# Explicit dependency tokens for the Newton inverse-square-root helper in a fused pre-norm attention and int8 FFN kernel

A Trainium2 kernel in raw Bass for eight cores, reviewed for correctness before it was run.

## The reference

~~~python
import numpy as np
import jax
import jax.numpy as jnp
def _softmax(x, axis=-1):
    return jax.nn.softmax(x, axis=axis)
def _gelu(x):
    return jax.nn.gelu(x, approximate=True)
def _silu(x):
    return jax.nn.silu(x)
def _sigmoid(x):
    return jax.nn.sigmoid(x)
def _layernorm(x, axis=-1, eps=1e-5):
    m = jnp.mean(x, axis=axis, keepdims=True)
    v = jnp.var(x, axis=axis, keepdims=True)
    return (x - m) / jnp.sqrt(v + eps)
def _scatter_add(tgt, idx, src, axis=0):
    return tgt.at[idx].add(src)
def _segment_sum(src, seg, n):
    return jax.ops.segment_sum(src, seg, n)
kernel_name = 'mk_seq_preln_d1_jaxref_2048_50e964'
def setup_inputs(seed: int = 0):
    np.random.seed(seed)
    _w = jnp.asarray
    def _L0_attn_setup():
        import jax, jax.numpy as jnp
        import numpy as np
        EPS = 1e-06
        def rms_norm(x, weight):
            xf = x.astype(jnp.float32)
            normed = xf * jax.lax.rsqrt(jnp.mean(xf * xf, axis=-1, keepdims=True) + EPS)
            return normed.astype(x.dtype) * weight
        B, S, E = (2, 4096, 2048)
        H, D, M = (16, 128, 1024)
        key = jax.random.key(seed)
        ks = jax.random.split(key, 8)
        std = 0.02
        return {'query_input': jax.random.normal(ks[0], (B, S, E), dtype=jnp.float32), 'W_in': jax.random.normal(ks[1], (H * D, E), dtype=jnp.float32) * std, 'W_q': jax.random.normal(ks[2], (D, D), dtype=jnp.float32) * std, 'W_k': jax.random.normal(ks[3], (D, D), dtype=jnp.float32) * std, 'W_v': jax.random.normal(ks[4], (D, D), dtype=jnp.float32) * std, 'stored_patterns': jax.random.normal(ks[5], (H, M, D), dtype=jnp.float32) * std, 'norm_query_w': jnp.ones((E,), dtype=jnp.float32), 'norm_retrieved_w': jnp.ones((H * D,), dtype=jnp.float32), 'beta': jnp.asarray(1.0, dtype=jnp.float32)}
    _L0_attn_in = _L0_attn_setup()
    def _L0_ffn_setup():
        import jax, jax.numpy as jnp
        import numpy as np
        HIDDEN = 2048
        INTER = 8192
        B, S = (4, 1024)
        def _qmatmul(x, w_int8, scale):
            y = jnp.einsum('bsh,ho->bso', x, w_int8.astype(x.dtype))
            return y * scale
        key = jax.random.key(seed)
        ks = jax.random.split(key, 7)
        x = jax.random.normal(ks[0], (B, S, HIDDEN), dtype=jnp.float32)
        w_gate = jax.random.randint(ks[1], (HIDDEN, INTER), -128, 128, dtype=jnp.int32).astype(jnp.int8)
        w_up = jax.random.randint(ks[2], (HIDDEN, INTER), -128, 128, dtype=jnp.int32).astype(jnp.int8)
        w_down = jax.random.randint(ks[3], (INTER, HIDDEN), -128, 128, dtype=jnp.int32).astype(jnp.int8)
        s_gate = jax.random.uniform(ks[4], (INTER,), dtype=jnp.float32) * 0.02 + 0.001
        s_up = jax.random.uniform(ks[5], (INTER,), dtype=jnp.float32) * 0.02 + 0.001
        s_down = jax.random.uniform(ks[6], (HIDDEN,), dtype=jnp.float32) * 0.02 + 0.001
        return {'x': x, 'w_gate': w_gate, 'w_up': w_up, 'w_down': w_down, 's_gate': s_gate, 's_up': s_up, 's_down': s_down}
    _L0_ffn_in = _L0_ffn_setup()
    _d = {
        "L0_attn_query_input": _L0_attn_in["query_input"],
        "L0_attn_W_in": _L0_attn_in["W_in"],
        "L0_attn_W_q": _L0_attn_in["W_q"],
        "L0_attn_W_k": _L0_attn_in["W_k"],
        "L0_attn_W_v": _L0_attn_in["W_v"],
        "L0_attn_stored_patterns": _L0_attn_in["stored_patterns"],
        "L0_attn_norm_query_w": _L0_attn_in["norm_query_w"],
        "L0_attn_norm_retrieved_w": _L0_attn_in["norm_retrieved_w"],
        "L0_attn_beta": _L0_attn_in["beta"],
        "L0_ffn_w_gate": _L0_ffn_in["w_gate"],
        "L0_ffn_w_up": _L0_ffn_in["w_up"],
        "L0_ffn_w_down": _L0_ffn_in["w_down"],
        "L0_ffn_s_gate": _L0_ffn_in["s_gate"],
        "L0_ffn_s_up": _L0_ffn_in["s_up"],
        "L0_ffn_s_down": _L0_ffn_in["s_down"],
    }
    _x0 = _d["L0_attn_query_input"]
    _d["L0_attn_query_input"] = jax.random.normal(jax.random.fold_in(jax.random.key(seed), 1), (2, 4096, 2048), dtype=_x0.dtype)
    del _x0
    return _d
def reference(L0_attn_query_input, L0_attn_W_in, L0_attn_W_q, L0_attn_W_k, L0_attn_W_v, L0_attn_stored_patterns, L0_attn_norm_query_w, L0_attn_norm_retrieved_w, L0_attn_beta, L0_ffn_w_gate, L0_ffn_w_up, L0_ffn_w_down, L0_ffn_s_gate, L0_ffn_s_up, L0_ffn_s_down):
    def _L0_attn_ref(query_input, W_in, W_q, W_k, W_v, stored_patterns, norm_query_w, norm_retrieved_w, beta):
        import jax, jax.numpy as jnp
        import numpy as np
        EPS = 1e-06
        def rms_norm(x, weight):
            xf = x.astype(jnp.float32)
            normed = xf * jax.lax.rsqrt(jnp.mean(xf * xf, axis=-1, keepdims=True) + EPS)
            return normed.astype(x.dtype) * weight
        B, S, E = query_input.shape
        H, M, D = stored_patterns.shape
        normed_q = rms_norm(query_input, norm_query_w)
        proj = normed_q @ W_in.T
        q = proj.reshape(B, S, H, D) @ W_q.T
        k = stored_patterns @ W_k.T
        v = stored_patterns @ W_v.T
        b = jax.nn.sigmoid(beta)
        scores = jnp.einsum('bshd,hmd->bhsm', q * b, k)
        probs = jax.nn.softmax(scores, axis=-1)
        attn_out = jnp.einsum('bhsm,hmd->bshd', probs, v)
        attn_flat = attn_out.reshape(B, S, H * D)
        retrieved = rms_norm(attn_flat, norm_retrieved_w)
        return retrieved + query_input
    def _L0_ffn_ref(x, w_gate, w_up, w_down, s_gate, s_up, s_down):
        import jax, jax.numpy as jnp
        import numpy as np
        HIDDEN = 2048
        INTER = 8192
        B, S = (4, 1024)
        def _qmatmul(x, w_int8, scale):
            y = jnp.einsum('bsh,ho->bso', x, w_int8.astype(x.dtype))
            return y * scale
        gate = jax.nn.silu(_qmatmul(x, w_gate, s_gate))
        up = _qmatmul(x, w_up, s_up)
        fuse = gate * up
        return _qmatmul(fuse, w_down, s_down)
    x = L0_attn_query_input
    x = x + _L0_attn_ref(_layernorm(x, axis=-1), L0_attn_W_in, L0_attn_W_q, L0_attn_W_k, L0_attn_W_v, L0_attn_stored_patterns, L0_attn_norm_query_w, L0_attn_norm_retrieved_w, L0_attn_beta)
    x = x + _L0_ffn_ref(_layernorm(x, axis=-1), L0_ffn_w_gate, L0_ffn_w_up, L0_ffn_w_down, L0_ffn_s_gate, L0_ffn_s_up, L0_ffn_s_down)
    return x
~~~

## The kernel before

This version failed with a data race:

~~~text
RaceCondition: Single-core race (core 0)
READ(u1_s) without proper synchronization with prior op WRITE(u1_s) which is DVE instruction #71, but this READ is only synchronized with DVE instructions through #70.
Prior Instruction I-9814 : DVE TensorScalarPtr out=[dt.float32@u1_s_set+10:[[16, 128], [1, 1]]] in=[dt.float32@mv1_s_set+11:[[16, 128], [1, 1]], 0.00001] op0=AluOpType.add reverse0=False op1=AluOpType.bypass reverse1=False apply_transpose=False is_tensor_scalar_addr=False is_scalar_tensor_tensor=False is_tensor_tensor_scan=False negate_second_output=False 
Current Instruction I-9818 : DVE TensorScalarPtr out=[dt.int32@nwi_s_set:[[8, 128], [1, 4]]] in=[dt.int32@u1_s_set+8:[[16, 128], [1, 4]], 1] op0=AluOpType.logical_shift_right reverse0=False op1=AluOpType.bypass reverse1=False apply_transpose=False is_tensor_scalar_addr=False is_scalar_tensor_tensor=False is_tensor_tensor_scan=False negate_second_output=False  update:S[dve]++1
~~~

~~~python
import numpy as np
import ml_dtypes
from contextlib import ExitStack
import concourse.bass as bass
import concourse.mybir as mybir
from concourse.bass_utils import run_bass_kernel_spmd
F32 = mybir.dt.float32
BF16 = mybir.dt.bfloat16
I8 = mybir.dt.int8
I32 = mybir.dt.int32
U8 = mybir.dt.uint8
AF = mybir.ActivationFunctionType
ALU = mybir.AluOpType
NCORE = 8
T = 1024
NT = 8
HT = 512
E = 2048
EC = 16
H = 16
D = 128
M = 1024
MC = 8
II = 8192
IC = 64
NQ = 4
EPS_LN = 1e-5
EPS_RMS = 1e-6
O_KT = 0
O_V = 32768
VW = 130
O_ET = 66048
O_PJ = 82432
O_A = 84480
O_NS = 117248
O_PAT = 125440
O_FUSE = 0
O_NQT = 131072
O_X = 163840
O_T3 = 180224
O_WR = 184320
O_W = 192512
ARENA = 208896
A_ONLY = 8
N_HALF = 9
class Lane:
    def __init__(self, sem):
        self.sem = sem
        self.n = 0
        self.ops = []
        self.seen = {}
    def wait(self, *toks):
        for tok in toks:
            if tok is None:
                continue
            sem, val = tok
            if self.seen.get(id(sem), 0) >= val:
                continue
            self.seen[id(sem)] = val
            self.ops.append(lambda En, s=sem, v=val: En.wait_ge(s, v))
    def do(self, fn, *toks):
        self.wait(*toks)
        self.ops.append(fn)
    def tick(self, fn, *toks):
        self.wait(*toks)
        self.n += 1
        self.ops.append(lambda En, fn=fn, s=self.sem: fn(En).then_inc(s, 1))
        return (self.sem, self.n)
class Slot:
    def __init__(self, sem):
        self.sem = sem
        self.n = 0
    def dma(self, lane, dst, src, *toks):
        lane.wait(*toks)
        self.n += 16
        lane.ops.append(lambda En, d=dst, s=src, h=self.sem: En.dma_start(out=d, in_=s).then_inc(h, 16))
        return (self.sem, self.n)
def _build_nc():
    nc = bass.Bass("TRN2", target_bir_lowering=False)
    def din(name, shape, dt):
        return nc.dram_tensor(name, shape, dt, kind="ExternalInput").ap()
    x_d = din("x", [NT, 128, E], F32)
    win_d = din("winT", [H, 128, E], F32)
    wq_d = din("wq", [128, 128], F32)
    wk_d = din("wk", [128, 128], F32)
    wvT_d = din("wvT", [128, 128], F32)
    patT_d = din("patT", [H, 128, M], F32)
    nqw_d = din("nqw", [128, EC], F32)
    wr_d = din("wr", [128, E], F32)
    sd_d = din("sd", [128, E], F32)
    sgc_d = din("sgc", [128, IC], F32)
    suc_d = din("suc", [128, IC], F32)
    beta_d = din("beta", [128, 1], F32)
    wg_d = din("wg", [IC, 128, E], I8)
    wu_d = din("wu", [IC, 128, E], I8)
    wd_d = din("wd", [NQ, 16, 128, E], I8)
    id_d = din("ident", [128, 128], BF16)
    out_d = nc.dram_tensor("out", [NT, 128, E], F32, kind="ExternalOutput").ap()
    x1sp_d = nc.dram_tensor("x1sp", [NT, 128, E], F32, kind="ExternalOutput").ap()
    ctx = ExitStack()
    with ctx:
        def sb(name, cols, dt):
            return ctx.enter_context(nc.sbuf_tensor(name, [128, cols], dt))
        AR = sb("arena", ARENA, U8)
        ARb = AR.bitcast(BF16)
        ARf = AR.bitcast(F32)
        ident = sb("ident_s", 128, BF16)
        wq = sb("wq_s", 128, BF16)
        wk = sb("wk_s", 128, BF16)
        wvT = sb("wvT_s", 128, BF16)
        gm = sb("gm_s", 128, BF16)
        nqw = sb("nqw_s", EC, F32)
        sgc = sb("sgc_s", IC, F32)
        suc = sb("suc_s", IC, F32)
        beta = sb("beta_s", 1, F32)
        bsig = sb("bsig_s", 1, F32)
        rs = sb("rs_s", NT * H, F32)
        bns = sb("bns_s", 4 * 24, F32)
        mv1 = sb("mv1_s", NT * 2, F32)
        u1 = sb("u1_s", NT * 2, F32)
        r1 = sb("r1_s", NT * 2, F32)
        c1 = sb("c1_s", NT * 4, F32)
        ssq = sb("ssq_s", NT, F32)
        rq = sb("rq_s", NT, F32)
        mv2 = sb("mv2_s", NT * 2, F32)
        r2 = sb("r2_s", NT, F32)
        n2 = sb("n2_s", NT, F32)
        nwa = sb("nwa_s", 8, F32)
        nwb = sb("nwb_s", 8, F32)
        nwi = sb("nwi_s", 8, I32)
        def bv(off, n):
            return ARb[:, off // 2: off // 2 + n]
        def fv(off, n):
            return ARf[:, off // 4: off // 4 + n]
        PS = ctx.enter_context(nc.psum_tensor("PS", [128, 4096], F32))
        PSb = PS.bitcast(BF16)
        def sem(name):
            return ctx.enter_context(nc.semaphore(name))
        pe = Lane(sem("pe"))
        act = Lane(sem("act"))
        dve = Lane(sem("dve"))
        pool = Lane(sem("pool"))
        sp = Lane(sem("sp"))
        s_const = Slot(sem("dconst"))
        s_small = Slot(sem("dsmall"))
        s_x = [Slot(sem("dx%d" % i)) for i in range(4)]
        s_w = [Slot(sem("dw%d" % i)) for i in range(4)]
        s_pat = [Slot(sem("dp%d" % i)) for i in range(2)]
        s_wr = Slot(sem("dwr"))
        s_spill = [Slot(sem("dsp%d" % i)) for i in range(NT)]
        s_wd = [Slot(sem("dwd%d" % i)) for i in range(8)]
        s_sd = Slot(sem("dsd"))
        s_xr = [Slot(sem("dxr%d" % i)) for i in range(4)]
        s_out = [Slot(sem("dout%d" % i)) for i in range(4)]
        def bank(b, n=512, at=0):
            return PS[:, b * 512 + at: b * 512 + at + n]
        bank_free = [[] for _ in range(8)]
        xb = [fv(O_X, 2048), fv(O_X + 8192, 2048), fv(O_A + 16384, 2048), fv(O_A + 24576, 2048)]
        ns = [bv(O_NS, 2048), bv(O_NS + 4096, 2048)]
        wb = [bv(O_W + i * 4096, 2048) for i in range(4)]
        patb = [bv(O_PAT + i * 2048, 1024) for i in range(2)]
        kT = bv(O_KT, 16384)
        v3 = bv(O_V, H * MC * VW).rearrange("p (g c) -> p g c", c=VW)
        eT = [bv(O_ET + i * 8192, 4096) for i in range(2)]
        pj = [bv(O_PJ + i * 1024, 512) for i in range(2)]
        A = bv(O_A, NT * E)
        A3 = A.rearrange("p (j c) -> p j c", c=E)
        nqT = [bv(O_NQT + hf * 16384, 8192).rearrange("p (ec t) -> p ec t", t=HT) for hf in range(2)]
        x1T = nqT
        t3 = fv(O_T3, 1024)
        wr = fv(O_WR, 2048)
        t_x = [None] * NT
        t_x[0] = s_x[0].dma(sp, xb[0], x_d[0])
        t_x[1] = s_x[1].dma(sp, xb[1], x_d[1])
        for dst, src in ((ident, id_d), (nqw, nqw_d), (beta, beta_d)):
            t_const = s_const.dma(act, dst[:], src)
        for dst, src in ((wk, wk_d), (wq, wq_d), (wvT, wvT_d)):
            t_small = s_small.dma(pool, dst[:], src)
        t_x[2] = s_x[2].dma(sp, xb[2], x_d[2])
        t_x[3] = s_x[3].dma(sp, xb[3], x_d[3])
        for dst, src in ((sgc, sgc_d), (suc, suc_d)):
            t_const = s_const.dma(act, dst[:], src)
        t_bsig = act.tick(lambda En: En.activation(bsig[:], beta[:], AF.Sigmoid), t_const)
        t = pe.tick(lambda En: En.matmul(bank(7, 128), wk[:], wq[:], start=True, stop=True), t_small)
        t_gm = dve.tick(lambda En: En.tensor_scalar(gm[:], bank(7, 128), bsig[:, 0:1], None, ALU.mult),
                        t, t_bsig)
        bank_free[7] = [t_gm]
        t_ones = dve.tick(lambda En: En.memset(v3[:, :, D:VW], 1.0))
        slots = [(0, h) for h in range(A_ONLY)]
        for h in range(A_ONLY, H):
            slots += [(0, h), (1, h)]
        slots += [(1, h) for h in range(A_ONLY)]
        NS = len(slots)
        w_heads = []
        w_index = []
        for hf, h in slots:
            if not w_heads or w_heads[-1] != h:
                w_heads.append(h)
            w_index.append(len(w_heads) - 1)
        e_heads = []
        for hf, h in slots:
            if h not in e_heads:
                e_heads.append(h)
        t_w = {}
        w_done = {}
        t_pat = {}
        pat_done = {}
        def load_w(n):
            if n < len(w_heads) and n not in t_w:
                t_w[n] = s_w[n % 4].dma(pool, wb[n % 4], win_d[w_heads[n]], w_done.get(n - 4))
        def load_pat(n):
            if n < H and n not in t_pat:
                t_pat[n] = s_pat[n % 2].dma(pool, patb[n % 2], patT_d[e_heads[n]], pat_done.get(n - 2))
        load_pat(0)
        load_w(0)
        pool.wait(t_x[3])
        load_pat(1)
        load_w(1)
        load_w(2)
        load_w(3)
        def newton(dst, src, n):
            ya, yb, yi = nwa[:, 0:n], nwb[:, 0:n], nwi[:, 0:n]
            t = dve.tick(lambda En: En.tensor_scalar(yi, src.bitcast(I32), 1, None,
                                                     ALU.logical_shift_right))
            t = dve.tick(lambda En: En.tensor_scalar(dst.bitcast(I32), yi, -1.0, 1597463007.0,
                                                     ALU.mult, ALU.add), t)
            for _ in range(3):
                t = dve.tick(lambda En: En.tensor_tensor(ya, dst, dst, ALU.mult), t)
                t = dve.tick(lambda En: En.scalar_tensor_tensor(yb, ya, -0.5, src, ALU.mult, ALU.mult), t)
                t = dve.tick(lambda En: En.scalar_tensor_tensor(dst, yb, 1.5, dst, ALU.add, ALU.mult), t)
            return t
        def moments(xt, k, mv, *toks):
            st = bns[:, k * 24:(k + 1) * 24]
            dve.wait(*toks)
            for i in range(4):
                t = dve.tick(lambda En, i=i: En.bn_stats(st[:, i * 6:(i + 1) * 6],
                                                         xt[:, i * 512:(i + 1) * 512]))
            return dve.tick(lambda En: En.bn_aggr(mv, st), t)
        t_c1 = [None] * NT
        t_nqs = [None] * NT
        nsfree = [None, None]
        t_nqT = [[], []]
        def ln_in(j):
            u, mv = u1[:, 2 * j:2 * j + 2], mv1[:, 2 * j:2 * j + 2]
            t = moments(xb[j % 4], j % 4, mv, t_x[j])
            dve.do(lambda En: En.tensor_scalar(u[:, 0:1], mv[:, 1:2], EPS_LN, None, ALU.add), t)
            return dve.tick(lambda En: En.tensor_scalar(u[:, 1:2], mv[:, 1:2], 1.0 + EPS_RMS,
                                                        EPS_RMS * EPS_LN, ALU.mult, ALU.add), t)
        def ln_cols(j, t):
            mv, r, c = mv1[:, 2 * j:2 * j + 2], r1[:, 2 * j:2 * j + 2], c1[:, 4 * j:4 * j + 4]
            t_nb = dve.tick(lambda En: En.tensor_scalar(c[:, 0:1], mv[:, 0:1], r[:, 1:2], -1.0,
                                                        ALU.mult, ALU.mult), t)
            dve.do(lambda En: En.tensor_scalar(c[:, 1:2], mv[:, 0:1], r[:, 0:1], -1.0, ALU.mult, ALU.mult))
            t_c1[j] = dve.tick(lambda En: En.tensor_scalar(c[:, 2:3], r[:, 0:1], 1.0, None, ALU.add))
            return t_nb
        def ln_apply(j, t_nb):
            r, c = r1[:, 2 * j:2 * j + 2], c1[:, 4 * j:4 * j + 4]
            t_nqs[j] = act.tick(lambda En: En.activation(ns[j % 2], xb[j % 4], AF.Identity, bias=c[:, 0:1],
                                                         scale=r[:, 1:2]), t_nb, t_x[j], nsfree[j % 2])
        def transposed(b, src, k0, n, *toks):
            pb = PSb[:, b * 1024: b * 1024 + n * 128]
            pe.wait(*bank_free[b], *toks)
            for i in range(n):
                f = lambda En, i=i: En.transpose(pb[:, i * 128:(i + 1) * 128],
                                                 src[:, (k0 + i) * 128:(k0 + i + 1) * 128], ident[:])
                if i < n - 1:
                    pe.do(f)
                else:
                    t = pe.tick(f)
            return pb.rearrange("p (k t) -> p k t", t=128), t
        def nqT_part(j, k0, n, b):
            pb, t = transposed(b, ns[j % 2], k0, n, t_nqs[j], t_const)
            if k0 + n == EC:
                nsfree[j % 2] = t
            hf, o = j // 4, (j % 4) * 128
            w3 = nqw[:, k0:k0 + n].unsqueeze(2).to_broadcast([128, n, 128])
            t = dve.tick(lambda En: En.tensor_tensor(nqT[hf][:, k0:k0 + n, o:o + 128], pb, w3, ALU.mult),
                         t, t_const)
            bank_free[b] = [t]
            t_nqT[hf].append(t)
        for j in range(4):
            u, r = u1[:, 2 * j:2 * j + 2], r1[:, 2 * j:2 * j + 2]
            t = ln_in(j)
            t = dve.tick(lambda En, u=u: En.reciprocal(u, u), t)
            t = act.tick(lambda En, u=u, r=r: En.sqrt(r, u), t)
            t_nb = ln_cols(j, t)
            ln_apply(j, t_nb)
            if j >= 1:
                nqT_part(j - 1, 0, 8, 2 * ((j - 1) % 2))
                nqT_part(j - 1, 8, 8, 2 * ((j - 1) % 2) + 1)
        nqT_part(3, 0, 8, 2)
        nqT_part(3, 8, 8, 3)
        for j in range(4, NT):
            t_x[j] = s_x[j % 4].dma(sp, xb[j % 4], x_d[j], t_nqs[j - 4], t_w[1])
        t_wr = s_wr.dma(sp, wr, wr_d)
        def rows_b():
            for jj in (4, 6):
                for j in (jj, jj + 1):
                    t = ln_in(j)
                    yield
                t = newton(r1[:, 2 * jj:2 * jj + 4], u1[:, 2 * jj:2 * jj + 4], 4)
                for j in (jj, jj + 1):
                    ln_apply(j, ln_cols(j, t))
                yield
                for j in (jj, jj + 1):
                    yield
                    nqT_part(j, 0, 8, 7)
                    yield
                    nqT_part(j, 8, 8, 7)
        t_kT = {}
        t_v = {}
        def kv(n, c, eng, b=7):
            h = e_heads[n]
            pat = patb[n % 2]
            pe.wait(t_pat[n], t_gm, *bank_free[b])
            if c < 2:
                t = pe.tick(lambda En: En.matmul(bank(b), gm[:], pat[:, c * 512:(c + 1) * 512],
                                                 start=True, stop=True))
                dst = kT[:, h * M + c * 512: h * M + (c + 1) * 512]
                src = bank(b)
            else:
                for i in range(4):
                    mc = (c - 2) * 4 + i
                    f = lambda En, i=i, mc=mc: En.matmul(bank(b, 128, i * 128), pat[:, mc * 128:(mc + 1) * 128],
                                                         wvT[:], start=True, stop=True)
                    if i < 3:
                        pe.do(f)
                    else:
                        t = pe.tick(f)
                g = h * MC + (c - 2) * 4
                dst = v3[:, g:g + 4, 0:D]
                src = bank(b).rearrange("p (g d) -> p g d", d=D)
            if c == 3:
                pat_done[n] = t
                load_pat(n + 2)
            if eng is act:
                t = act.tick(lambda En: En.activation(dst, src, AF.Copy), t)
            else:
                t = dve.tick(lambda En: En.tensor_copy(dst, src), t)
            bank_free[b] = [t]
            (t_kT if c < 2 else t_v).setdefault(h, []).append(t)
        t_pj = {}
        def proj(s, k0, k1):
            hf, h = slots[s]
            n = w_index[s]
            if k0 == 0:
                pe.wait(t_w[n], *t_nqT[hf], *bank_free[6])
            w = wb[n % 4]
            for ec in range(k0, k1):
                f = lambda En, ec=ec: En.matmul(bank(6), w[:, ec * 128:(ec + 1) * 128], nqT[hf][:, ec, :],
                                                start=(ec == 0), stop=(ec == EC - 1))
                if ec < EC - 1:
                    pe.do(f)
            if k1 == EC:
                t = pe.tick(f)
                if s + 1 == NS or w_index[s + 1] != n:
                    w_done[n] = t
                    load_w(n + 4)
                t_pj[s] = dve.tick(lambda En: En.tensor_copy(pj[s % 2], bank(6)), t)
                bank_free[6] = [t_pj[s]]
        t_exp = {}
        def scores(s, p):
            hf, h = slots[s]
            b = 2 * (p % 2)
            pe.wait(t_pj[s], t_kT[h][p // 2], *bank_free[b], *bank_free[b + 1])
            for i in range(2):
                mc = 2 * p + i
                f = lambda En, i=i, mc=mc: En.matmul(bank(b + i), kT[:, h * M + mc * 128: h * M + (mc + 1) * 128],
                                                     pj[s % 2], start=True, stop=True)
                if i == 0:
                    pe.do(f)
                else:
                    t = pe.tick(f)
            t = act.tick(lambda En: En.activation(eT[s % 2][:, p * 1024:(p + 1) * 1024], bank(b, 1024), AF.Exp), t)
            bank_free[b] = [t]
            bank_free[b + 1] = [t]
            t_exp[s] = t
        t_A = [None, None]
        def values(s, j):
            hf, h = slots[s]
            b = 4 + j // 2
            o = (j % 2) * 132
            if j % 2 == 0:
                pe.wait(*bank_free[b])
            pe.wait(t_exp[s], *t_v[h], t_ones)
            for mc in range(MC):
                f = lambda En, mc=mc: En.matmul(bank(b, 129, o),
                                                eT[s % 2][:, mc * 512 + j * 128: mc * 512 + (j + 1) * 128],
                                                v3[:, h * MC + mc, 0:129], start=(mc == 0), stop=(mc == MC - 1))
                if mc < MC - 1:
                    pe.do(f)
                else:
                    t = pe.tick(f)
            if j % 2 == 1:
                u3 = bank(b, 264).rearrange("p (j c) -> p j c", c=132)
                j0 = hf * 4 + j - 1
                r = rs[:, h * NT + j0: h * NT + j0 + 2]
                t = dve.tick(lambda En: En.reciprocal(r, u3[:, :, 128]), t)
                t = dve.tick(lambda En: En.tensor_tensor(A3[:, j0:j0 + 2, h * 128:(h + 1) * 128], u3[:, :, 0:128],
                                                         r.unsqueeze(2).to_broadcast([128, 2, 128]), ALU.mult),
                             t, *(t_nqs if hf else t_nqs[:4]))
                bank_free[b] = [t]
                t_A[hf] = t
        t_spill = [None] * NT
        t_x1T = [[], []]
        t_x1n = [None] * NT
        def rows_g(hf, banks):
            js = [hf * 4 + i for i in range(4)]
            j0 = js[0]
            for j in js:
                if j < j0 + 2:
                    t_x[j] = s_x[j % 2].dma(sp, xb[j % 2], x_d[j], t_nqs[NT - 1],
                                            t_spill[j - 2] if j >= 2 else None, t_x1n[j - 2] if j >= 2 else None)
                t_ssq = act.tick(lambda En, j=j: En.activation(ns[j % 2], A3[:, j, :], AF.Square,
                                                               accum_out=ssq[:, j:j + 1]),
                                 t_A[hf], nsfree[j % 2])
                nsfree[j % 2] = t_ssq
                if j % 2 == 1:
                    yield
            q = rq[:, j0:j0 + 4]
            t = dve.tick(lambda En: En.tensor_scalar(ssq[:, j0:j0 + 4], ssq[:, j0:j0 + 4], 1.0 / E, EPS_RMS,
                                                     ALU.mult, ALU.add), t_ssq)
            dve.wait(t)
            t_rq = newton(q, ssq[:, j0:j0 + 4], 4)
            yield
            for jj in (j0, j0 + 2):
                pair = (jj, jj + 1)
                for j in pair:
                    x = xb[j % 2]
                    c = c1[:, 4 * j:4 * j + 4]
                    t = dve.tick(lambda En: En.tensor_scalar(x, x, c[:, 2:3], c[:, 1:2], ALU.mult, ALU.add),
                                 t_x[j], t_c1[j], t_rq)
                    for hh in range(2):
                        cs = slice(hh * 1024, (hh + 1) * 1024)
                        t = dve.tick(lambda En, cs=cs: En.scalar_tensor_tensor(t3, A3[:, j, cs], rq[:, j:j + 1],
                                                                               wr[:, cs], ALU.mult, ALU.mult),
                                     t, t_wr)
                        t = dve.tick(lambda En, cs=cs: En.tensor_tensor(x[:, cs], x[:, cs], t3, ALU.add), t)
                        if hh == 0:
                            yield
                    t_spill[j] = s_spill[j].dma(sp, x1sp_d[j], x, t)
                    yield
                    t = moments(x, j % 4, mv2[:, 2 * j:2 * j + 2], t)
                    yield
                m2 = mv2[:, 2 * jj:2 * jj + 4].rearrange("p (j k) -> p j k", k=2)
                u = u1[:, 2 * jj:2 * jj + 2]
                t = dve.tick(lambda En: En.tensor_scalar(u, m2[:, :, 1], EPS_LN, None, ALU.add), t)
                dve.wait(t)
                t = newton(r2[:, jj:jj + 2], u, 2)
                t = dve.tick(lambda En: En.scalar_tensor_tensor(n2[:, jj:jj + 2], m2[:, :, 0], -1.0,
                                                                r2[:, jj:jj + 2], ALU.mult, ALU.mult), t)
                for j in pair:
                    t_x1n[j] = act.tick(lambda En, j=j: En.activation(ns[j % 2], xb[j % 2], AF.Identity,
                                                                      bias=n2[:, j:j + 1], scale=r2[:, j:j + 1]),
                                        t, nsfree[j % 2])
                    if j + 2 < j0 + 4:
                        t_x[j + 2] = s_x[j % 2].dma(sp, xb[j % 2], x_d[j + 2], t_spill[j], t_x1n[j])
                yield
                for j in pair:
                    yield
                    for k0 in (0, 8):
                        b = banks[(k0 // 8) % len(banks)]
                        pb, t = transposed(b, ns[j % 2], k0, 8, t_x1n[j])
                        if k0 == 8:
                            nsfree[j % 2] = t
                        o = (j % 4) * 128
                        t = dve.tick(lambda En, k0=k0, pb=pb, o=o: En.tensor_copy(
                            x1T[hf][:, k0:k0 + 8, o:o + 128], pb), t)
                        bank_free[b] = [t]
                        t_x1T[hf].append(t)
                        if k0 == 0:
                            yield
        def step(gen):
            if gen is not None:
                next(gen, None)
        for c in range(4):
            kv(0, c, act, 4 + c)
        proj(0, 0, EC)
        side = rows_b()
        for s in range(NS):
            hf, h = slots[s]
            if s == A_ONLY:
                for _ in side:
                    pass
                side = None
            if s == NS - A_ONLY:
                side = rows_g(0, [7])
            nxt = None
            if s + 1 < NS and slots[s + 1][0] == 0:
                nxt = e_heads.index(slots[s + 1][1])
            for p in range(4):
                scores(s, p)
                if s + 1 < NS and p < 2:
                    proj(s + 1, 8 * p, 8 * p + 8)
                if nxt is not None:
                    kv(nxt, p, dve)
                if s > 0:
                    values(s - 1, p)
                step(side)
                if s >= NS - A_ONLY:
                    step(side)
        for _ in side:
            pass
        side = rows_g(1, [6, 7])
        fuse = bv(O_FUSE, IC * T).rearrange("p (ic t) -> p ic t", t=T)
        items = [(ic, (0,)) for ic in range(N_HALF)] + [(ic, (1,)) for ic in range(N_HALF)]
        items += [(ic, (0, 1)) for ic in range(N_HALF, IC)]
        NI = len(items)
        t_wg = {}
        up_done = {}
        t_fuse = [None] * IC
        sgs = [bv(O_ET, 1024), bv(O_ET + 2048, 1024), bv(O_T3, 1024), bv(O_T3 + 2048, 1024)]
        sg_free = [None] * 4
        def load_gu(i):
            if i >= NI:
                return
            ic = items[i][0]
            a, b = (2 * i) % 4, (2 * i) % 4 + 1
            if i < 2:
                n0 = len(w_heads)
                f0 = [w_done[n] for n in range(n0 - 4, n0)]
            else:
                f0 = [up_done[i - 2]]
            t_wg[i] = (s_w[a].dma(pool, wb[a], wg_d[ic], *f0), s_w[b].dma(pool, wb[b], wu_d[ic], *f0))
        load_gu(0)
        load_gu(1)
        def item(i, late=None):
            ic, hfs = items[i]
            nh = len(hfs)
            if nh == 1:
                bg = 2 * (i % 2)
                bu = bg + 1
            else:
                bg = 4 * (i % 2)
                bu = bg + 2
            wg, wu = wb[(2 * i) % 4], wb[(2 * i) % 4 + 1]
            for k, (b0, w) in enumerate(((bg, wg), (bu, wu))):
                pe.wait(t_wg[i][k])
                for n, hf in enumerate(hfs):
                    pe.wait(*bank_free[b0 + n], *t_x1T[hf])
                    for hc in range(EC):
                        f = lambda En, n=n, hf=hf, hc=hc, b0=b0, w=w: En.matmul(
                            bank(b0 + n), w[:, hc * 128:(hc + 1) * 128], x1T[hf][:, hc, :],
                            start=(hc == 0), stop=(hc == EC - 1))
                        if n == nh - 1 and hc == EC - 1:
                            t = pe.tick(f)
                        else:
                            pe.do(f)
                if k == 0:
                    t_g = t
                    if late is not None:
                        late()
                else:
                    t_u = t
            up_done[i] = t_u
            load_gu(i + 2)
            z = (i % 2) if i < 2 * N_HALF + 4 else 2 + i % 2
            sg = sgs[z][:, 0:512 * nh]
            t_s = act.tick(lambda En: En.activation(sg, bank(bg, 512 * nh), AF.Silu, scale=sgc[:, ic:ic + 1]),
                           t_g, sg_free[z], pv_done[0])
            c0 = hfs[0] * 512
            t = dve.tick(lambda En: En.scalar_tensor_tensor(fuse[:, ic, c0:c0 + 512 * nh], bank(bu, 512 * nh),
                                                            suc[:, ic:ic + 1], sg, ALU.mult, ALU.mult), t_u, t_s)
            sg_free[z] = t
            for n in range(nh):
                bank_free[bg + n] = [t_s]
                bank_free[bu + n] = [t]
            t_fuse[ic] = t
        pv_done = [None]
        def tail_values():
            for j in range(4):
                values(NS - 1, j)
            pv_done[0] = (pe.sem, pe.n)
        for i in range(NI):
            if i == 0:
                item(0, tail_values)
            else:
                if i == N_HALF:
                    for _ in side:
                        pass
                    t_gend = (dve.sem, dve.n)
                item(i)
                for _ in range(4):
                    step(side)
        sdt = fv(O_WR, 2048)
        wdb = [bv(O_X + i * 4096, 2048) for i in range(3)] + [bv(O_NQT + i * 4096, 2048) for i in range(5)]
        xr = [fv(O_NQT + 20480 + i * 2048, 512) for i in range(4)]
        ob = [fv(O_X + 12288, 512), fv(O_X + 14336, 512), fv(O_NQT + 28672, 512), fv(O_NQT + 30720, 512)]
        h_end = up_done[NI - 1]
        g_end = [t_x1n[NT - 1], t_x1n[NT - 2], t_spill[NT - 1], t_spill[NT - 2]]
        t_sd = s_sd.dma(sp, sdt, sd_d, t_gend)
        NG = NQ * 16
        t_wd = {}
        wd_done = {}
        def load_wd(g):
            if g < NG and g not in t_wd:
                toks = [wd_done.get(g - 8)]
                if g < 8:
                    toks += g_end if g < 3 else [h_end]
                t_wd[g] = s_wd[g % 8].dma(pool, wdb[g % 8], wd_d[g // 16, g % 16], *toks)
        for g in range(8):
            load_wd(g)
        fb = [bg for bg in range(8)]
        jorder = fb[4:] + fb[:4] if (NI - 1) % 2 == 0 else fb[:4] + fb[4:]
        t_xr = {}
        ep = {}
        t_out = {}
        pairs = [(q, j) for q in range(NQ) for j in jorder]
        def load_xr(k):
            if k < len(pairs):
                q, j = pairs[k]
                t_xr[k] = s_xr[k % 4].dma(act, xr[k % 4], x1sp_d[j][:, q * 512:(q + 1) * 512],
                                          t_spill[j], ep.get(k - 4), h_end)
        for k in range(4):
            load_xr(k)
        def epilogue(k, t):
            q, j = pairs[k]
            o = ob[k % 4]
            t = dve.tick(lambda En: En.tensor_tensor(o, bank(j), sdt[:, q * 512:(q + 1) * 512], ALU.mult),
                         t, t_sd, t_out.get(k - 4), h_end, *g_end)
            bank_free[j] = [t]
            t = dve.tick(lambda En: En.tensor_tensor(o, o, xr[k % 4], ALU.add), t, t_xr[k])
            ep[k] = t
            t_out[k] = s_out[k % 4].dma(sp, out_d[j][:, q * 512:(q + 1) * 512], o, t)
            load_xr(k + 4)
        def down(q, g, j, c):
            ic = g * 4 + c
            return lambda En: En.matmul(bank(j), fuse[:, ic, j * 128:(j + 1) * 128],
                                        wdb[(q * 16 + g) % 8][:, c * 512:(c + 1) * 512],
                                        start=(ic == 0), stop=(ic == IC - 1))
        for q in range(NQ):
            for g in range(14):
                pe.wait(t_wd[q * 16 + g], *[t_fuse[g * 4 + c] for c in range(4)])
                for j in jorder:
                    if g == 0:
                        pe.wait(*bank_free[j])
                    for c in range(4):
                        if j == jorder[-1] and c == 3:
                            wd_done[q * 16 + g] = pe.tick(down(q, g, j, c))
                        else:
                            pe.do(down(q, g, j, c))
                load_wd(q * 16 + g + 8)
            pe.wait(t_wd[q * 16 + 14], t_wd[q * 16 + 15], *t_fuse[56:])
            for k, j in enumerate(jorder):
                for g in (14, 15):
                    for c in range(4):
                        if g == 15 and c == 3:
                            t = pe.tick(down(q, g, j, c))
                        else:
                            pe.do(down(q, g, j, c))
                epilogue(q * 8 + k, t)
            wd_done[q * 16 + 14] = t
            wd_done[q * 16 + 15] = t
            load_wd(q * 16 + 22)
            load_wd(q * 16 + 23)
        for k in range(len(pairs) - 4, len(pairs)):
            sp.wait(t_out[k])
        blk = ctx.enter_context(nc.Block())
        blk.tensor(lambda En: [f(En) for f in pe.ops])
        blk.scalar(lambda En: [f(En) for f in act.ops])
        blk.vector(lambda En: [f(En) for f in dve.ops])
        blk.sync(lambda En: [f(En) for f in sp.ops])
        blk.gpsimd(lambda En: [f(En) for f in pool.ops])
    return nc
_NC_CACHE = [None]
def _get_nc():
    if _NC_CACHE[0] is None:
        _NC_CACHE[0] = _build_nc()
    return _NC_CACHE[0]
def _prepare(L0_attn_query_input, L0_attn_W_in, L0_attn_W_q, L0_attn_W_k, L0_attn_W_v,
             L0_attn_stored_patterns, L0_attn_norm_query_w, L0_attn_norm_retrieved_w,
             L0_attn_beta, L0_ffn_w_gate, L0_ffn_w_up, L0_ffn_w_down, L0_ffn_s_gate,
             L0_ffn_s_up, L0_ffn_s_down):
    def f32(a):
        return np.asarray(a, dtype=np.float32)
    x = np.ascontiguousarray(f32(L0_attn_query_input))
    B, S, E_ = x.shape
    xt = x.reshape(B * S, E_)
    winT = np.ascontiguousarray(f32(L0_attn_W_in).reshape(H, 128, EC, 128).transpose(0, 3, 2, 1)).reshape(H, 128, E)
    wq = np.ascontiguousarray(f32(L0_attn_W_q))
    wk = np.ascontiguousarray(f32(L0_attn_W_k))
    wvT = np.ascontiguousarray(f32(L0_attn_W_v).T)
    patT = np.ascontiguousarray(f32(L0_attn_stored_patterns).transpose(0, 2, 1))
    nqw = np.ascontiguousarray(f32(L0_attn_norm_query_w).reshape(EC, 128).T)
    wr = np.ascontiguousarray(np.broadcast_to(f32(L0_attn_norm_retrieved_w), (128, E)))
    sd = np.ascontiguousarray(np.broadcast_to(f32(L0_ffn_s_down), (128, E)))
    sgc = np.ascontiguousarray(f32(L0_ffn_s_gate).reshape(IC, 128).T)
    suc = np.ascontiguousarray(f32(L0_ffn_s_up).reshape(IC, 128).T)
    beta = np.ascontiguousarray(np.broadcast_to(f32(L0_attn_beta).reshape(1, 1), (128, 1)))
    wg8 = np.asarray(L0_ffn_w_gate, dtype=np.int8)
    wu8 = np.asarray(L0_ffn_w_up, dtype=np.int8)
    wd8 = np.asarray(L0_ffn_w_down, dtype=np.int8)
    wg = np.ascontiguousarray(wg8.reshape(EC, 128, IC, 128).transpose(2, 1, 0, 3)).reshape(IC, 128, E)
    wu = np.ascontiguousarray(wu8.reshape(EC, 128, IC, 128).transpose(2, 1, 0, 3)).reshape(IC, 128, E)
    wd = np.ascontiguousarray(wd8.reshape(16, 4, 128, NQ, 512).transpose(3, 0, 2, 1, 4)).reshape(NQ, 16, 128, E)
    ident = np.eye(128, dtype=ml_dtypes.bfloat16)
    shared = dict(winT=winT, wq=wq, wk=wk, wvT=wvT, patT=patT, nqw=nqw, wr=wr, sd=sd,
                  sgc=sgc, suc=suc, beta=beta, wg=wg, wu=wu, wd=wd, ident=ident)
    in_maps = []
    for c in range(NCORE):
        xs = np.ascontiguousarray(xt[c * T:(c + 1) * T].reshape(NT, 128, E))
        in_maps.append(dict(shared, x=xs))
    return in_maps, (B, S, E_)
def kernel(**inputs):
    in_maps, (B, S, E_) = _prepare(**inputs)
    nc = _get_nc()
    res = run_bass_kernel_spmd(nc, in_maps, core_ids=list(range(NCORE)))
    outs = [np.asarray(res.results[c]["out"], dtype=np.float32).reshape(T, E_) for c in range(NCORE)]
    return np.concatenate(outs, axis=0).reshape(B, S, E_)
~~~

## The change

The kernel runs layer norm, Hopfield-style attention, a second norm and an int8 gated FFN on 1024 tokens per core, with hand-written semaphores recorded in per-engine `Lane` lists. The change gives `newton` a `*toks` parameter, so its first shift instruction waits for whatever wrote `src`. All three callers now pass the token of the producing Vector instruction. `rows_b` gains a wait it lacked, and the two calls in `rows_g` hand their wait to the helper instead of calling `dve.wait(t)` beforehand.

~~~diff
--- before.py
+++ after.py
@@ -217,12 +217,12 @@
         load_pat(1)
         load_w(1)
         load_w(2)
         load_w(3)
-        def newton(dst, src, n):
+        def newton(dst, src, n, *toks):
             ya, yb, yi = nwa[:, 0:n], nwb[:, 0:n], nwi[:, 0:n]
             t = dve.tick(lambda En: En.tensor_scalar(yi, src.bitcast(I32), 1, None,
-                                                     ALU.logical_shift_right))
+                                                     ALU.logical_shift_right), *toks)
             t = dve.tick(lambda En: En.tensor_scalar(dst.bitcast(I32), yi, -1.0, 1597463007.0,
                                                      ALU.mult, ALU.add), t)
             for _ in range(3):
                 t = dve.tick(lambda En: En.tensor_tensor(ya, dst, dst, ALU.mult), t)
@@ -297,9 +297,9 @@
             for jj in (4, 6):
                 for j in (jj, jj + 1):
                     t = ln_in(j)
                     yield
-                t = newton(r1[:, 2 * jj:2 * jj + 4], u1[:, 2 * jj:2 * jj + 4], 4)
+                t = newton(r1[:, 2 * jj:2 * jj + 4], u1[:, 2 * jj:2 * jj + 4], 4, t)
                 for j in (jj, jj + 1):
                     ln_apply(j, ln_cols(j, t))
                 yield
                 for j in (jj, jj + 1):
@@ -419,10 +419,9 @@
                     yield
             q = rq[:, j0:j0 + 4]
             t = dve.tick(lambda En: En.tensor_scalar(ssq[:, j0:j0 + 4], ssq[:, j0:j0 + 4], 1.0 / E, EPS_RMS,
                                                      ALU.mult, ALU.add), t_ssq)
-            dve.wait(t)
-            t_rq = newton(q, ssq[:, j0:j0 + 4], 4)
+            t_rq = newton(q, ssq[:, j0:j0 + 4], 4, t)
             yield
             for jj in (j0, j0 + 2):
                 pair = (jj, jj + 1)
                 for j in pair:
@@ -444,10 +443,9 @@
                     yield
                 m2 = mv2[:, 2 * jj:2 * jj + 4].rearrange("p (j k) -> p j k", k=2)
                 u = u1[:, 2 * jj:2 * jj + 2]
                 t = dve.tick(lambda En: En.tensor_scalar(u, m2[:, :, 1], EPS_LN, None, ALU.add), t)
-                dve.wait(t)
-                t = newton(r2[:, jj:jj + 2], u, 2)
+                t = newton(r2[:, jj:jj + 2], u, 2, t)
                 t = dve.tick(lambda En: En.scalar_tensor_tensor(n2[:, jj:jj + 2], m2[:, :, 0], -1.0,
                                                                 r2[:, jj:jj + 2], ALU.mult, ALU.mult), t)
                 for j in pair:
                     t_x1n[j] = act.tick(lambda En, j=j: En.activation(ns[j % 2], xb[j % 2], AF.Identity,
~~~

## The check

The check is the build for the chip, then a run in the instruction-level simulator with its race detector on. The run must end, and the outputs must be finite and agree with the reference within bounds. The ways it can end:

A. it passes
B. a data race: two accesses to the same memory (SBUF, PSUM or DRAM) that nothing orders, a PSUM bank conflict among them
C. a semaphore race: a wait that different increments can meet, or an increment or clear that is not ordered with a wait and can change what the wait sees
D. deadlock or hang: instructions wait on each other for ever, whether the build finds the cycle, the simulator stops, or the run times out
E. NaN or inf turns up in an output or on the way
F. wrong values: finite, but they differ from the reference by more than the check allows
G. a read of memory that was never written or still holds another tile's data, or an access out of bounds
H. the build refuses the kernel: no space, an operand or instruction that the hardware rules do not allow, or a check of the builder such as low-precision accumulation
I. the chip stops the program with an error

## The review, before the run

**The edit.** `ln_in` writes `u[:, 0:1]` with `dve.do` and `u[:, 1:2]` with a tick, and returns that tick. The earlier report speaks of synchronisation "through #70", so waiting on a later Vector tick covers the earlier un-ticked write. The first four rows already depend on this through `En.reciprocal(u, u)`. In `rows_b`, `t` is the tick of `ln_in(jj + 1)`, which also follows row `jj`. The shift read of `u1[8:12]` is now ordered. This is the semaphore that the Trainium skill, "VectorE: DVE Perf Modes", asks for on a same-engine read after write. The reported race is closed.

**Checked and safe up to slot 24.**
- `nwa`, `nwb`, `nwi`: every `newton` step waits for the previous one.
- `eT[s % 2]`: the `Exp` waits for a PE tick that follows `values(s - 2, 3)`.
- `pj[s % 2]`: the copy waits for a PE tick after `scores(s - 2, …)`.
- Banks 0–7: every reuse goes through `bank_free`. Bank 7 is shared by `kv` and `nqT_part` in order.
- A rows 4–7 overlay `xb[2]` and `xb[3]`. For hf=1 the write waits for all of `t_nqs`, which is complete because `side` is drained at s=8.
- Deadlock: every wait names a token recorded earlier in one sequential Python order, so no cycle can form.
- `s_const` and `s_small` are waited on only at their full totals, 80 and 48.
- Build: only waits changed, and the previous version reached the simulator.

**Least trusted: `rows_g`.** Lane operations are stored and called only at the end, by `blk.vector(lambda En: [f(En) for f in dve.ops])`. Any lambda must therefore bind its loop variables at creation. Helpers such as `ln_in` and `kv` get fresh locals per call. The early loop uses `u=u, r=r`, and the activations use `j=j`.

The Vector instructions inside the `for j in pair` loop do not:

`t = dve.tick(lambda En: En.tensor_scalar(x, x, c[:, 2:3], c[:, 1:2], ALU.mult, ALU.add), t_x[j], t_c1[j], t_rq)`

`x` and `c` are generator locals, rebound for each row. When the operation is emitted the generator has finished. For hf=0, `x` is then `xb[3 % 2] = xb[1]` and `c` is row 3's columns. The two following lambdas bind only `cs`, so `A3[:, j, cs]`, `rq[:, j:j + 1]` and `x` also resolve to row 3. The `u`, `m2` and `jj` lambdas resolve to `jj = j0 + 2`.

The tokens, by contrast, are evaluated when recorded. The first such instruction (row 0) waits for `t_x[0]`, which is `s_x[0]` at 48 (`x_d[0]`, `x_d[4]`, `x_d[0]` again). It actually reads and writes `xb[1]`. That buffer was last written by the third DMA on `s_x[1]`, also 48.

The Vector lane has seen `s_x[1]` only up to 32, from row 5's `moments`. The wait for 48 comes only with row 1's instruction. `t_c1[0]` and `t_rq` bring nothing from that DMA, because ACT never waited for it either. Per the Trainium skill, "DMA: Bandwidth & Descriptors", only the full completion count shows that the data has landed. A detector working by synchronisation should report DVE's read of the arena against this DMA write, even if the transfer ended long before.

If it did not, the values would still be wrong. `s_spill[j].dma(sp, x1sp_d[j], x, t)` and `moments(x, …)` take the correct `xb[0]`, which never receives the residual. `xb[1]` is scaled repeatedly with row 3's coefficients.

**Numerics.** The bit-trick seed plus three Newton steps is ample for fp32. `A`, `eT`, `kT` and `v3` (ones columns included) are written before they are read.

Chances: A 3%, B 85%, C 1%, D 1%, E 2%, F 6%, G 1%, H 1%, I 0%.

Forecast: B

## The result

The version failed with a data race.

~~~text
RaceCondition: Single-core race (core 0)
READ(arena) without proper synchronization with prior op WRITE(arena) that updates dx1 to 48, but this READ only waited on dx1 >= 32. The prior op is SDMA packets on HWDGE queue of SP (qSPDynamicHW) engines 0,1,2,3,4,5,6,7,8,9,10,11,12,13,14,15 (#10 on engine 0).
Prior Instruction I-11096 :  SP DMACopy out=[dt.float32@arena_set+43008:[[52224, 128], [1, 2048]]] in=[dt.float32@x_set+262144:[[2048, 128], [1, 2048]]] queue=qSPDynamicHW mode=Copy oob_is_err=True cce_op=AluOpType.bypass single_packet=False ant_dge_precooked=True  update:S[dx1]+=16
Current Instruction I-10292 : DVE TensorScalarPtr out=[dt.float32@arena_set+43008:[[52224, 128], [1, 2048]]] in=[dt.float32@arena_set+43008:[[52224, 128], [1, 2048]], dt.float32@c1_s_set+14:[[32, 128], [1, 1]], dt.float32@c1_s_set+13:[[32, 128], [1, 1]]] op0=AluOpType.mult reverse0=False op1=AluOpType.add reverse1=False apply_transpose=False is_tensor_scalar_addr=False is_scalar_tensor_tensor=False is_tensor_tensor_scan=False negate_second_output=False  update:S[dve]++1
~~~

## The repair

A later version passed the same check. Against the failing version:

~~~diff
--- before.py
+++ after.py
@@ -427,14 +427,14 @@
                 for j in pair:
                     x = xb[j % 2]
                     c = c1[:, 4 * j:4 * j + 4]
-                    t = dve.tick(lambda En: En.tensor_scalar(x, x, c[:, 2:3], c[:, 1:2], ALU.mult, ALU.add),
+                    t = dve.tick(lambda En, x=x, c=c: En.tensor_scalar(x, x, c[:, 2:3], c[:, 1:2], ALU.mult, ALU.add),
                                  t_x[j], t_c1[j], t_rq)
                     for hh in range(2):
                         cs = slice(hh * 1024, (hh + 1) * 1024)
-                        t = dve.tick(lambda En, cs=cs: En.scalar_tensor_tensor(t3, A3[:, j, cs], rq[:, j:j + 1],
+                        t = dve.tick(lambda En, cs=cs, j=j: En.scalar_tensor_tensor(t3, A3[:, j, cs], rq[:, j:j + 1],
                                                                                wr[:, cs], ALU.mult, ALU.mult),
                                      t, t_wr)
-                        t = dve.tick(lambda En, cs=cs: En.tensor_tensor(x[:, cs], x[:, cs], t3, ALU.add), t)
+                        t = dve.tick(lambda En, cs=cs, x=x: En.tensor_tensor(x[:, cs], x[:, cs], t3, ALU.add), t)
                         if hh == 0:
                             yield
                     t_spill[j] = s_spill[j].dma(sp, x1sp_d[j], x, t)
@@ -443,9 +443,9 @@
                     yield
                 m2 = mv2[:, 2 * jj:2 * jj + 4].rearrange("p (j k) -> p j k", k=2)
                 u = u1[:, 2 * jj:2 * jj + 2]
-                t = dve.tick(lambda En: En.tensor_scalar(u, m2[:, :, 1], EPS_LN, None, ALU.add), t)
+                t = dve.tick(lambda En, u=u, m2=m2: En.tensor_scalar(u, m2[:, :, 1], EPS_LN, None, ALU.add), t)
                 t = newton(r2[:, jj:jj + 2], u, 2, t)
-                t = dve.tick(lambda En: En.scalar_tensor_tensor(n2[:, jj:jj + 2], m2[:, :, 0], -1.0,
+                t = dve.tick(lambda En, jj=jj, m2=m2: En.scalar_tensor_tensor(n2[:, jj:jj + 2], m2[:, :, 0], -1.0,
                                                                 r2[:, jj:jj + 2], ALU.mult, ALU.mult), t)
                 for j in pair:
                     t_x1n[j] = act.tick(lambda En, j=j: En.activation(ns[j % 2], xb[j % 2], AF.Identity,
~~~

## Which parts matter

Each of these was run through the same check:

- only the part of the repair at lines 430 to 430 (from `t = dve.tick(lambda En: En.tensor_scalar(x, x, c[:, 2:3], c[:, 1:2], A`) of the failing version: failed with a data race, as before
- only the part of the repair at lines 434 to 437 (from `t = dve.tick(lambda En, cs=cs: En.scalar_tensor_tensor(t3, A3[:, j, cs`) of the failing version: failed with a data race, as before
- only the part of the repair at lines 446 to 448 (from `t = dve.tick(lambda En: En.tensor_scalar(u, m2[:, :, 1], EPS_LN, None,`) of the failing version: failed with a data race, as before
- the repair without its part at lines 430 to 430 (from `t = dve.tick(lambda En: En.tensor_scalar(x, x, c[:, 2:3], c[:, 1:2], A`) of the failing version: failed with a data race, as before
- the repair without its part at lines 434 to 437 (from `t = dve.tick(lambda En, cs=cs: En.scalar_tensor_tensor(t3, A3[:, j, cs`) of the failing version: failed with a data race, as before
- the repair without its part at lines 446 to 448 (from `t = dve.tick(lambda En: En.tensor_scalar(u, m2[:, :, 1], EPS_LN, None,`) of the failing version: read memory that it had not written, or went out of bounds ("RuntimeError: Attempt to read data for sbuf tensor mv2_s (id: 25) accessed memory that's uninitialized")

## Why

**Cause.** Each `Lane` stores lambdas, and they are called only when `blk.vector(lambda En: [f(En) for f in dve.ops])` builds the Vector stream. By then the `rows_g` generators have run to their end. A lambda that names a generator local without binding it gets that local's last value. The wait tokens are evaluated when the operation is recorded.

The faulty line is `t = dve.tick(lambda En: En.tensor_scalar(x, x, c[:, 2:3], c[:, 1:2], ALU.mult, ALU.add),`. In `rows_g(0, [7])` the last row is 3. Every copy of this instruction in that half therefore uses `x = xb[1]` and row 3's slice of `c1`.

**The message agrees number by number.**
- The operand `arena_set+43008` counts floats. 43008 × 4 = 172032 = `O_X` + 8192, which is `xb[1]`.
- The scalars `c1_s_set+14` and `+13` are 4·3 + 2 and 4·3 + 1, row 3's columns.
- The prior DMA reads `x_set+262144` = 1·128·2048, which is row 1. It is the third DMA on `s_x[1]` (rows 1, 5, 1), so it raises `dx1` to 48.

Row 0's instruction waits for `t_x[0]`, which is `dx0` at 48. Vector last waited on `dx1` for row 5, at 32. The wait for 48 is first attached to row 1's instruction, later in the lane. The reported read had waited only for 32, so it is row 0's.

**The repair.** The runs of parts show that all three parts are needed.
- Line 430 binds `x` and `c`, so row 0 touches `xb[0]`, the buffer its token covers. The repair without this part still races.
- Lines 434 to 437 bind `j` and `x` for the two residual operations. With line 430 alone, `En.tensor_tensor(x[:, cs], x[:, cs], t3, ALU.add)` for row 0 would still work on `xb[1]`. Both runs that lack this part but have line 430 fail with a race, which fits.
- Lines 446 to 448 bind `u`, `m2` and `jj`. Without them the first pair's `m2[:, :, 1]` resolves to rows 2 and 3 of `mv2`, which are not yet written. That run stopped on uninitialised `mv2_s`.

This is a cure, because each instruction now names the row its waits were computed for. Adding a wait on `t_x[1]` to row 0 would order the reported pair but leave the wrong buffer in use (not run).

**Unrelated lines.** The `*toks` edit did its own job. The earlier `u1` race in `rows_b` is gone, and the run reached `rows_g`. In `rows_g` the edit only moves an equivalent wait into the helper. The unbound lambdas were already in the version before, whose run stopped earlier.

**Not settled.** The partial runs that raced print no message, so their instruction is inferred. Single bindings inside a part, such as `j=j` or `c=c` alone, were not run separately. The second half, `rows_g(1, [6, 7])`, has the same fault by reading but is not shown failing.

## On a chip

Yes, by the code: whatever the timing, Vector would update `xb[1]` with row 3's coefficients while the spill and `moments` of rows 0 and 2 use an `xb[0]` without the residual, so the output would be wrong. The first pair's variance instruction would also read `mv2` columns not yet written, and put its result in `u1` columns that the first pair's `newton` call does not read. No chip run is shown.

## The review in hindsight

The forecast and the mechanism were right. The deciding step was to separate two moments: tokens "are evaluated when recorded", while `x` and `c` are read after the generator has finished. Counting `s_x[1]` then gave 48 needed against 32 seen, at row 0, and the tool reported the same two counts.

There is one real flaw. The review saw that "The `u`, `m2` and `jj` lambdas resolve to `jj = j0 + 2`" and did not follow it. For the first pair this makes `m2` the columns of rows 2 and 3, and `moments` writes those later in the same lane. The fallback "the values would still be wrong" was thus incomplete, and the list of buffers written before they are read left out `mv2`. The repair without lines 446 to 448 stopped on that uninitialised read.

## What to carry to other kernels

When instructions are recorded as lambdas and emitted later, check every free name in each lambda against the loop or generator that rebinds it; waits computed at recording time do not follow the late value. A race report whose buffer or scalar offsets belong to another row than its waits points to a wrong operand or a wrong token, so decode the offsets before adding a wait. Bind all such names together: here each part of the repair left out gave a failure, and one of them was of another kind. A fix for the first reported race says nothing about code the run had not yet reached.
